# A change to a kernel

A Trainium2 kernel in Tile. Each change is traced through the code before it is run; then its result is given, and at the end why.

## The inputs

From the reference program:

~~~python
kernel_name = 'mk_decoder_postln_d1_seqx_r2_e6e1c2'
~~~

The reference program's inputs, by name, type and shape:

~~~text
x: float32 [16, 256, 512]
ctx_1024: float32 [16, 256, 512]
L0_attn_W_Iq: float32 [512, 128]
L0_attn_W_Ik: float32 [512, 128]
L0_attn_W_Iw: float32 [512, 4]
L0_attn_gate_bias: float32 [4]
L0_attn_head_bias: float32 [16]
L0_attn_W_q: float32 [512, 512]
L0_attn_W_k: float32 [512, 512]
L0_attn_W_v: float32 [512, 512]
L0_attn_W_gv: float32 [512, 512]
L0_attn_W_go: float32 [512, 512]
L0_attn_W_o: float32 [512, 512]
L0_attn_variance_ema: float32 []
L0_xattn_Wq: float32 [512, 512]
L0_xattn_Wkv: float32 [1024, 512]
L0_xattn_Wout: float32 [512, 512]
L0_xattn_lna_g: float32 [512]
L0_xattn_lna_b: float32 [512]
L0_xattn_lnb_g: float32 [32]
L0_xattn_lnb_b: float32 [32]
L0_xattn_Wqh: float32 [32, 32]
L0_xattn_bqh: float32 [32]
L0_xattn_Wkh: float32 [32, 32]
L0_xattn_bkh: float32 [32]
L0_xattn_Wvh: float32 [32, 32]
L0_xattn_bvh: float32 [32]
L0_xattn_theta: float32 []
L0_xattn_threshold: float32 []
L0_xattn_factor: float32 []
L0_xattn_temp: float32 []
L0_ffn_W_in: float32 [512, 2048]
L0_ffn_b_in: float32 [2048]
L0_ffn_W_out: float32 [2048, 512]
L0_ffn_b_out: float32 [512]
~~~

## The kernel

This version passes the check below. Parts that the changes do not touch are left out, as marked.

~~~python
import math
from contextlib import ExitStack
import numpy as np
import concourse.bass as bass
import concourse.tile as tile
from concourse import bass_isa, mybir
from concourse.masks import make_identity
from concourse._compat import with_exitstack
F32 = mybir.dt.float32
BF16 = mybir.dt.bfloat16
I32 = mybir.dt.int32
AF = mybir.ActivationFunctionType
ALU = mybir.AluOpType
AX = mybir.AxisListType
PSUM = bass.MemoryType.PSUM
DRAM = bass.MemoryType.DRAM
P = 128
B, T, C = 16, 256, 512
NTOK = B * T
NT = NTOK // P
H, HD, IH = 16, 32, 4
HPI = H // IH
KC = C // P
W0, W1 = 128, 256
SEG = W0 + W1
SEGS = ((0, W0), (W0, W1))
ES = 16
# ... lines 28 to 39 stand in the diff
TINY = 2.0**-126
LOW12 = -4096
class Kernel:
    def __init__(self, ctx, tc, ap):
        self.ctx, self.tc, self.nc, self.ap = ctx, tc, tc.nc, ap
        self.n = 0
    def pool(self, name, bufs=1, space=None, stack=None):
        kw = {"space": space} if space is not None else {}
        return (stack or self.ctx).enter_context(self.tc.tile_pool(name=name, bufs=bufs, **kw))
    def t(self, pool, shape, tag, dtype=F32, bufs=None):
        self.n += 1
        return pool.tile(list(shape), dtype, tag=tag, name=f"{tag}_{self.n}", bufs=bufs)
    def constants(self):
        nc, ap = self.nc, self.ap
# ... lines 54 to 88 stand in the diff
        v = self.nc.vector
        v.tensor_add(s, a, b)
        v.tensor_sub(t, s, a)
        v.tensor_sub(e, b, t)
        v.tensor_sub(t, s, t)
        v.tensor_sub(t, a, t)
# ... lines 95 to 99 left out
    def sigmoid(self, pool, z, out, n):
# ... lines 101 to 105 left out
        v.tensor_scalar(t, y, 1.4426950408889634, 0.5, op0=ALU.mult, op1=ALU.add)
        v.tensor_scalar(k, t, MAGIC, -MAGIC, op0=ALU.add, op1=ALU.add)
        v.tensor_tensor(t, k, t, op=ALU.is_gt)
        v.tensor_sub(k, k, t)
        v.scalar_tensor_tensor(y, k, -0.693359375, y, op0=ALU.mult, op1=ALU.add)
        v.scalar_tensor_tensor(y, k, 2.12194440e-4, y, op0=ALU.mult, op1=ALU.add)
        v.tensor_mul(r, y, y)
        v.tensor_scalar(p, y, 1.9875691500e-4, 1.3981999507e-3, op0=ALU.mult, op1=ALU.add)
# ... lines 114 to 134 left out
        v.tensor_scalar(p2, k, 126.0, TWO23, op0=ALU.add, op1=ALU.mult)
        v.tensor_mul(s, s, p2.bitcast(F32))
        v.tensor_scalar(s, s, 2.0, 1.0, op0=ALU.mult, op1=ALU.add)
        v.reciprocal(out, s)
    def gates(self):
        nc, ap = self.nc, self.ap
        v, g = nc.vector, nc.gpsimd
        NO = NT * IH
        self.wc = self.t(self.cp, [P, NO + H], "wc")
        self.w = self.wc[:, :NO].rearrange("p (n h) -> p n h", h=IH)
# ... lines 145 to 150 stand in the diff
                                ap["W_Iw"].rearrange("k h -> (k h)").partition_broadcast(P))
            c = self.t(p1, [P, 4 * NO], "c")
            s = self.t(p1, [P, 4 * NO], "s")
            bb = self.t(p1, [P, 4 * NO], "bb")
            t = self.t(p1, [P, 4 * NO], "t")
            v.memset(c, 0.0)
            KK = 8
            for k0 in range(0, C, KK):
                xs = self.x[:, :, k0 : k0 + KK].rearrange("p n k -> p k n")
                xh = self.t(p2, [P, KK, NT], "xh")
                xl = self.t(p2, [P, KK, NT], "xl")
                v.tensor_scalar(xh.bitcast(I32), xs.bitcast(I32), LOW12, None, op0=ALU.bitwise_and)
                g.tensor_sub(xl, xs, xh)
                wk = wb[:, k0 : k0 + KK, :]
                wh = self.t(p2, [P, KK, IH], "wh")
                wl = self.t(p2, [P, KK, IH], "wl")
                v.tensor_scalar(wh.bitcast(I32), wk.bitcast(I32), LOW12, None, op0=ALU.bitwise_and)
                g.tensor_sub(wl, wk, wh)
                shape = [P, KK, NT, IH]
                bx = lambda a: a.unsqueeze(3).to_broadcast(shape)
                bw = lambda a: a.unsqueeze(2).to_broadcast(shape)
                q1 = self.t(p2, shape, "q1")
                q2 = self.t(p2, shape, "q2")
                q3 = self.t(p2, shape, "q3")
# ... lines 175 to 180 left out
                for j in range(KK // 4):
                    sl = slice(j * 4 * NO, (j + 1) * 4 * NO)
                    v.tensor_add(s, c, q1f[:, sl])
# ... lines 184 to 186 left out
                    v.tensor_sub(bb, q1f[:, sl], bb)
                    v.tensor_add(bb, bb, q2f[:, sl])
                    v.tensor_add(bb, bb, t)
                    v.tensor_add(c, s, bb)
            z = self.t(p1, [P, NO + H], "z")
            c3 = c.rearrange("p (l m) -> p l m", l=4)
            v.tensor_add(t[:, 0:NO], c3[:, 0], c3[:, 1])
            v.tensor_add(s[:, 0:NO], c3[:, 2], c3[:, 3])
# ... lines 195 to 210 stand in the diff
            self.sp = self.pool("sel", 2, stack=st)
            self.ps = self.pool("ps1", 1, PSUM, stack=st)
            self.load_attention_weights(wp)
            top = self.t(wp, [P, 1], "top")
            few = self.t(wp, [P, 1], "few", I32)
            nc.vector.tensor_reduce(top, self.kscale, AX.X, ALU.max)
            nc.vector.tensor_scalar(few, top, 4.0 * SHORT, None, op0=ALU.is_le)
            flag = nc.values_load(few[0:1, 0:1], min_val=0, max_val=1)
            with self.tc.If(flag == 1) as cmp:
                self.attend_all(SHORT)
            with cmp.Else():
# ... lines 222 to 257 stand in the diff
        for n, name in enumerate(("W_Iq", "W_Ik", "W_q", "W_k", "W_v", "W_gv", "W_go", "W_o")):
            m = ap[name].shape[1]
            W[name] = self.t(wp, [P, KC, m], name)
            eng = nc.sync if n % 2 else nc.scalar
            eng.dma_start(W[name], ap[name].rearrange("(c p) m -> p c m", p=P))
        self.cos = self.t(wp, [P, T], "cos")
# ... lines 264 to 271 stand in the diff
        nc.vector.reciprocal(ema, ema)
        self.kscale = self.t(wp, [P, H], "kscale")
        nc.vector.tensor_mul(self.kscale, self.ch, self.ch)
# ... lines 275 to 295 stand in the diff
            return ps
# ... lines 297 to 307 stand in the diff
                v.tensor_mul(rot, ps, self.sin)
# ... lines 309 to 340 stand in the diff
            v.scalar_tensor_tensor(gate[:, o : o + w], gate[:, o : o + w], self.w[:, 2 * b + s, i : i + 1],
                                   self.causal[:, o : o + w], op0=ALU.mult, op1=ALU.mult)
# ... lines 343 to 463 stand in the diff
        ag = self.t(pool, [P, 2], "ln_a")
        nc.vector.bn_stats(st, x)
        nc.vector.bn_aggr(ag, st)
        nc.vector.tensor_scalar_add(ag[:, 1:2], ag[:, 1:2], EPS)
        nc.gpsimd.tensor_tensor(ag[:, 1:2], ag[:, 1:2], self.half_neg[:, 0:1], op=ALU.pow)
        nc.vector.tensor_scalar(out, x, ag[:, 0:1], ag[:, 1:2], op0=ALU.subtract, op1=ALU.mult)
# ... lines 470 to 475 stand in the diff
            self.ps = self.pool("ps2", 1, PSUM, stack=st)
            self.load_cross_weights()
            self.cross_rope()
            half = []
            for g in range(2):
                xg = self.t(self.wp, [P, C], f"xg{g}")
                for k in range(8):
                    b = 8 * g + k
                    eng = nc.sync if k % 2 else nc.scalar
                    eng.dma_start(xg[k * ES : (k + 1) * ES, :], self.x[0:ES, 2 * b, :])
                half.append(xg)
            cg = []
            for g in range(2):
                t = self.t(self.fp, [P, C], f"ya{g}")
                nc.sync.dma_start(t, ap["ctx"][g * P : (g + 1) * P, :])
                cg.append(t)
            y = self.focus([self.features(t, f"a{g}") for g, t in enumerate(half)], None, B * H * 32 * HD, "y")
            for n in range(NT):
                self.layer_norm(self.fp, self.x[:, n, :], self.x[:, n, :])
            ya = self.focus([self.features(t, f"a{g}") for g, t in enumerate(cg)], None, B * H * 32 * HD, "ya")
            o = self.focus(y, ya, B * H * T * HD, "y")
            for g in range(2):
                ps = self.t(self.ps, [P, C], "mm", bufs=2)
                for c in range(KC):
                    self.mm(ps, o[g][:, c, :], self.wout[:, c, :], c == 0, c == KC - 1)
                xg = half[g]
                v.tensor_add(xg, xg, ps)
                self.layer_norm(self.fp, xg, xg)
                for k in range(8):
                    b = 8 * g + k
                    eng = nc.sync if k % 2 else nc.scalar
                    eng.dma_start(self.x[0:ES, 2 * b, :], xg[k * ES : (k + 1) * ES, :])
    def load_cross_weights(self):
        nc, ap, wp = self.nc, self.ap, self.wp
        v, g = nc.vector, nc.gpsimd
        def load(name, shape, src, eng):
            t = self.t(wp, shape, name)
# ... lines 513 to 528 left out
        self.limit, self.factor = col("threshold", nc.scalar), col("factor", nc.sync)
# ... lines 530 to 533 left out
        for j in range(P // HD):
            sl = slice(j * HD, (j + 1) * HD)
# ... lines 536 to 543 left out
        for j in range(KC):
            blk = s4[:, j * 8 : (j + 1) * 8, :]
            g.affine_select(out=blk, in_=blk, pattern=[[-ES, 8], [0, ES]], compare_op=ALU.is_ge,
                            fill=0.0, base=0, channel_multiplier=1)
            g.affine_select(out=blk, in_=blk, pattern=[[ES, 8], [0, ES]], compare_op=ALU.is_ge,
                            fill=0.0, base=ES - 1, channel_multiplier=-1)
        self.other = self.t(wp, [P, KC, P], "other", BF16)
        v.tensor_scalar(self.other, same, -1.0, 1.0, op0=ALU.mult, op1=ALU.add)
        on, off, sc = (self.t(wp, [P, 1], n) for n in ("t_on", "t_off", "t_sc"))
# ... lines 553 to 555 left out
        v.scalar_tensor_tensor(sc, on, temp, off, op0=ALU.mult, op1=ALU.add)
        g.tensor_tensor(sc, sc, self.half_neg[:, 0:1], op=ALU.pow)
        v.scalar_tensor_tensor(sc, on, sc, off, op0=ALU.mult, op1=ALU.add)
# ... lines 559 to 562 left out
    def cross_rope(self):
        nc = self.nc
        v = nc.vector
        wp = self.wp
# ... lines 567 to 583 left out
        nc.gpsimd.iota(a, pattern=[[1, ES]], base=0, channel_multiplier=0, allow_small_or_imprecise_dtypes=True)
# ... lines 585 to 603 left out
        ps = self.t(self.ps, [P, KC, P], "tp", bufs=1)
# ... lines 605 to 609 left out
    def norm_features(self, x, tag):
        nc = self.nc
        v = nc.vector
        ps = self.t(self.ps, [P, P], "mm", bufs=2)
# ... lines 614 to 616 left out
        wide = lambda a: a.unsqueeze(1).to_broadcast([P, KC, P])
        v.tensor_sub(out, x, wide(ps))
        sq = self.t(self.fp, [P, KC, P], "sq", bufs=2)
        nc.scalar.activation(sq, out, AF.Square)
        ps = self.t(self.ps, [P, P], "mm", bufs=2)
# ... lines 622 to 624 left out
        nc.scalar.activation(r, ps, AF.Sqrt, bias=self.eps)
# ... lines 626 to 631 left out
    def norm_heads(self, x, gb):
        nc = self.nc
        v = nc.vector
        ps = self.t(self.ps, [P, KC, P], "mm", bufs=2)
# ... lines 636 to 638 left out
        sq = self.t(self.fp, [P, KC, P], "sq", bufs=2)
        nc.scalar.activation(sq, out, AF.Square)
        ps = self.t(self.ps, [P, KC, P], "mm", bufs=2)
        self.mm(ps, self.head_mean, sq)
        nc.scalar.activation(sq, ps, AF.Sqrt, bias=self.eps)
# ... lines 644 to 650 left out
        ps = self.t(self.ps, [P, KC, P], "mm", bufs=2)
# ... lines 652 to 666 left out
    def focus(self, xq, xkv, count, tag):
        nc = self.nc
        v = nc.vector
        part = self.t(self.fp, [P, 2], "part")
# ... lines 671 to 674 left out
        ps = self.t(self.ps, [P, 2], "mm", bufs=2)
        self.mm(ps, self.ones, part)
        diff, stop, go = (self.t(self.fp, [P, 1], n) for n in ("diff", "stop", "go"))
        v.tensor_reduce(diff, ps, AX.X, ALU.add)
        v.tensor_scalar_mul(diff, diff, 1.0 / count)
        v.scalar_tensor_tensor(stop, diff, self.factor, self.limit, op0=ALU.mult, op1=ALU.add)
# ... lines 681 to 689 left out
    def focus_tile(self, g, xq, xkv, kept, change):
# ... lines 691 to 698 left out
        vv = self.cross_product(self.wkv, C, nq, f"v{g}", False)
        yield True
        for it in range(3):
# ... lines 702 to 708 left out
            k, vv = lin["k"], lin["v"]
# ... lines 710 to 718 left out
            nmax = self.t(self.fp, [P, H], f"nmax{g}")
            total = self.t(self.fp, [P, H], f"total{g}")
            for j in range(HPI):
                sl = slice(j * HD, (j + 1) * HD)
# ... lines 723 to 729 left out
                for c in range(KC):
                    n = j * KC + c
                    nc.scalar.activation(p[:, n, :], ps[:, c, :], AF.Exp, bias=nmax[:, n : n + 1], scale=SCALE,
                                         accum_out=total[:, n : n + 1])
# ... lines 734 to 736 left out
            av = self.t(self.ps, [P, KC, P], "av", bufs=1)
            for j in range(HPI):
# ... lines 739 to 741 left out
                pT = self.t(self.fp, [P, KC, P], "pT", bufs=2)
                v.tensor_copy(pT, ps)
                for c in range(KC):
                    cols = slice(j * HD, (j + 1) * HD)
# ... lines 746 to 760 left out
        v.tensor_scalar(x, x, scale, MAGIC, op0=ALU.mult, op1=ALU.add)
# ... lines 762 to 768 left out
    def tensor_scales(self, pool, part, tag):
        nc = self.nc
        one, amax, scale, inv = (self.t(pool, [P, 1], tag + n) for n in ("one", "amax", "scale", "inv"))
# ... lines 772 to 775 left out
    def ffn_weights(self, fp, ps, wi, wo, inv_in, inv_out):
        nc, ap = self.nc, self.ap
        v = nc.vector
        with ExitStack() as s2:
            p2 = self.pool("wraw", 3, stack=s2)
            amax, scale = (self.t(p2, [P, 2 * NF], n, bufs=1) for n in ("w_amax", "w_scale"))
            for f in range(NF):
                rows = slice(f * P, (f + 1) * P)
                for n, name in enumerate(("W_in", "W_out")):
                    raw = self.t(p2, [P, C], name)
                    (nc.scalar if n else nc.sync).dma_start(raw, ap[name][rows, :])
                    one = slice(2 * f + n, 2 * f + n + 1)
# ... lines 788 to 797 left out
    def ffn(self, out):
        nc, ap = self.nc, self.ap
        v = nc.vector
        TB = 4
        NB = NT // TB
        with ExitStack() as st:
            fp = self.pool("ffn", 1, stack=st)
            ps = self.pool("ps3", 2, PSUM, stack=st)
            dram = self.pool("spill", 1, DRAM, stack=st)
# ... lines 807 to 819 left out
            xs, xi = self.tensor_scales(fp, xmax, "x")
# ... lines 821 to 823 left out
            with ExitStack() as s2:
                p2 = self.pool("up", 2, stack=s2)
                for b in range(NB):
                    xT = self.t(p2, [P, 2, KC, TB * P], "xT", BF16)
# ... lines 828 to 837 left out
                    sp = self.t(dram, [P, NF, TB * P], f"h{b}")
# ... lines 839 to 852 left out
            with ExitStack() as s2:
                p2 = self.pool("down", 3, stack=s2)
                for b in range(NB):
                    pd = [self.t(ps, [P, C], f"down{n}", bufs=1) for n in range(TB)]
                    Q = 4
                    for f0 in range(0, NF, Q):
# ... lines 859 to 865 left out
                        part = [self.t(p2, [P, Q, TB * P], f"part{k}", BF16, bufs=2) for k in range(3)]
# ... lines 867 to 870 left out
                        for n in range(TB):
                            for f in range(Q):
                                for k in range(3):
                                    self.mm(pd[n], part[k][:, f, n * P : (n + 1) * P], wo[:, f0 + f, :],
                                            f0 + f + k == 0, f0 + f + k == NF + 1)
                    for n in range(TB):
                        xs = self.x[:, b * TB + n, :]
                        y = self.t(p2, [P, C], "y")
                        v.tensor_add(y, pd[n], b_out)
                        nc.gpsimd.tensor_add(y, y, xs)
                        self.layer_norm(p2, y, y)
                        nc.sync.dma_start(out[(b * TB + n) * P : (b * TB + n + 1) * P, :], y)
def rope_tables():
    dim = HD
    f = np.float32
    ext = 131072 / 4096
    scaled = f(10000.0 * ext ** (dim / (dim - 2)))
    idx = np.arange(0, dim, 2, dtype=f) / f(dim)
    inv = f(1.0) / scaled ** idx
# ... lines 890 to 892 left out
    scale = f(1.0) + f(31.0) * ramp
    fr = np.arange(T, dtype=f)[:, None] / scale[None, :] * inv[None, :]
    emb = np.concatenate([fr, fr], axis=1)[:, ::2]
    pair = (np.arange(P) % HD) // 2
    a = np.ascontiguousarray(emb[:, pair].T)
    return np.cos(a).astype(f), np.sin(a).astype(f)
def swap_matrix():
    m = np.zeros((P, P), np.float32)
# ... lines 901 to 904 left out
def base_frequencies():
    mel = 2595.0 * np.log10(1.0 + 4000.0 / 200.0)
    lin = np.linspace(0.0, mel, HD // 2)
    fb = (200.0 * (10.0 ** (lin / 2595.0) - 1.0) / 1000.0).astype(np.float32)
    return np.ascontiguousarray(fb[(np.arange(P) % HD) // 2].reshape(P, 1))
@with_exitstack
# ... lines 911 to 917 stand in the diff
    k.ffn(out)
def layout(inputs):
    a = {n: np.asarray(v) for n, v in inputs.items()}
    attn = lambda n: a["L0_attn_" + n]
    xattn = lambda n: a["L0_xattn_" + n]
    ffn = lambda n: a["L0_ffn_" + n]
    row = lambda v: v.reshape(1, -1)
    per_head = lambda v: np.tile(v, P // HD).reshape(P, 1)
    def blocks(w):
        m = np.zeros((P, P), w.dtype)
# ... lines 928 to 934 stand in the diff
        r[n] = row(attn(n))
    for n in ("Wq", "Wkv", "Wout"):
        r[n] = xattn(n).T
    for n in "qkv":
        r[f"W{n}h"] = blocks(xattn(f"W{n}h"))
        r[f"b{n}h"] = per_head(xattn(f"b{n}h"))
    for n in ("lna_g", "lna_b"):
        r[n] = xattn(n).reshape(KC, P).T
# ... lines 943 to 946 left out
    r["W_in"], r["W_out"] = ffn("W_in").T, ffn("W_out")
    r["b_in"], r["b_out"] = ffn("b_in").reshape(NF, P).T, row(ffn("b_out"))
    r["c_swap"], r["c_fb"] = swap_matrix(), base_frequencies()
    r["c_cos"], r["c_sin"] = rope_tables()
    return {n: np.ascontiguousarray(v) for n, v in r.items()}
def kernel(**inputs):
# ... lines 953 to 956 left out
    for n, a in layout(inputs).items():
        arrays[f"in_{n}_dram"] = a
        ap[n] = nc.dram_tensor(f"in_{n}_dram", a.shape, mybir.dt.from_np(a.dtype), kind="ExternalInput").ap()
    out = nc.dram_tensor("out_0_dram", (NTOK, C), F32, kind="ExternalOutput").ap()
# ... lines 961 to 963 left out
    return r.results[0]["out_0_dram"].reshape(B, T, C)
~~~

## The check

Each version is built for the chip and then run in the instruction-level simulator with its race detector on. The run must end, and the outputs must be finite and agree with the reference within bounds. A version can fail by a data race, a semaphore race, a deadlock, NaN or inf, wrong values, a read of memory that it has not written, or a refusal by the build. The simulator fills memory that was never written with NaN and refuses most reads of bytes that still belong to an earlier tile. Tile gives a tile its slot at its first write; tiles of one tag take their slots in the order in which the code first writes them, while other ready work may be reordered; a deadlock over slots is found when the kernel is built.

## Change 1, to the kernel above

~~~diff
--- before.py
+++ after.py
@@ -28,12 +28,15 @@
 FF = 2048
 NF = FF // P
 EPS = 1e-5
-K_BASE, K_MIN, K_MAX = 256.0, 32.0, 512.0
+K_BASE, K_MIN = 256.0, 32.0
 SINK = 4
 MAGIC = 12582912.0
 TWO23 = 8388608.0
 NEG = -1.0e30
-LOGIT_MIN = -87.33
+BIG = 3.0e38
+FAR = 512.0
+RANK0 = 31
+TWO40 = 2.0**40
 SCALE = 1.0 / math.sqrt(HD)
 SHORT = 64
 EXP_LOW, EXP_HIGH = -87.8, 88.8
@@ -54,35 +57,61 @@
         cp = self.cp = self.pool("const")
         self.ident = self.t(cp, [P, P], "ident")
         make_identity(nc, self.ident)
+        self.ident_bf = self.t(cp, [P, P], "ident_bf", BF16)
+        nc.vector.tensor_copy(self.ident_bf, self.ident)
         self.neg_ident = self.t(cp, [P, P], "neg_ident", BF16)
         nc.vector.tensor_scalar_mul(self.neg_ident, self.ident, NEG)
-        self.causal = self.t(cp, [P, SEG], "causal")
-        nc.gpsimd.memset(self.causal, 1.0)
+        with ExitStack() as st:
+            self.key_constants(cp, self.pool("setup", stack=st))
+        self.seen = self.t(cp, [P, 2, HPI], "seen")
+        nc.gpsimd.iota(self.seen, pattern=[[P, 2], [0, HPI]], base=1, channel_multiplier=1,
+                       allow_small_or_imprecise_dtypes=True)
+        self.half_row = self.t(cp, [P, 2, HPI], "half_row")
         for i, (o, w) in enumerate(SEGS):
-            seg = self.causal[:, o : o + w]
+            nc.gpsimd.memset(self.half_row[:, i, :], w / 2)
+        self.half_neg = self.t(cp, [P, IH * HPI], "half_neg")
+        nc.gpsimd.memset(self.half_neg, -0.5)
+        self.swap = self.t(cp, [P, P], "swap")
+        nc.sync.dma_start(self.swap, ap["c_swap"])
+    def key_constants(self, cp, tp):
+        nc = self.nc
+        causal = self.causal = self.t(cp, [P, SEG], "causal")
+        nc.gpsimd.memset(causal, 1.0)
+        for i, (o, w) in enumerate(SEGS):
+            seg = causal[:, o : o + w]
             nc.gpsimd.affine_select(
                 out=seg, in_=seg, pattern=[[-1, w]], compare_op=ALU.is_ge,
                 fill=0.0, base=P * i, channel_multiplier=1,
             )
         self.shift = self.t(cp, [P, SEG], "shift")
-        nc.vector.tensor_scalar_add(self.shift, self.causal, -1.0)
+        nc.vector.tensor_scalar_add(self.shift, causal, -1.0)
         for o, _ in SEGS:
             nc.vector.scalar_tensor_tensor(
-                self.shift[:, o : o + SINK], self.causal[:, o : o + SINK], 2.0,
+                self.shift[:, o : o + SINK], causal[:, o : o + SINK], 2.0,
                 self.shift[:, o : o + SINK], op0=ALU.mult, op1=ALU.add,
             )
-        self.rank = self.t(cp, [P, W1], "rank")
-        nc.gpsimd.iota(self.rank, pattern=[[1, W1]], base=1, channel_multiplier=0,
+        self.rank = self.t(cp, [P, W1 - RANK0], "rank")
+        nc.gpsimd.iota(self.rank, pattern=[[1, W1 - RANK0]], base=RANK0 + 1, channel_multiplier=0,
                        allow_small_or_imprecise_dtypes=True)
-        self.seen = self.t(cp, [P, 2, HPI], "seen")
-        nc.gpsimd.iota(self.seen, pattern=[[P, 2], [0, HPI]], base=1, channel_multiplier=1,
-                       allow_small_or_imprecise_dtypes=True)
-        self.zeros = self.t(cp, [P, W1], "zeros")
-        nc.gpsimd.memset(self.zeros, 0.0)
-        self.half_neg = self.t(cp, [P, IH * HPI], "half_neg")
-        nc.gpsimd.memset(self.half_neg, -0.5)
-        self.swap = self.t(cp, [P, P], "swap")
-        nc.sync.dma_start(self.swap, ap["c_swap"])
+        self.far = self.t(cp, [P, P], "far", BF16)
+        nc.vector.tensor_scalar_mul(self.far, self.ident, -FAR)
+        full = self.t(tp, [P, 2, W1], "tie_f")
+        nc.gpsimd.memset(full, -0.5)
+        for n in range(2):
+            nc.gpsimd.affine_select(
+                out=full[:, n, :], in_=full[:, n, :], pattern=[[1, W1]], compare_op=ALU.is_ge,
+                fill=0.5, base=-P * n, channel_multiplier=-1,
+            )
+        self.order = self.t(cp, [P, 2, W1], "order", BF16)
+        nc.vector.tensor_copy(self.order, full)
+        self.one = self.t(cp, [1, P], "one", BF16)
+        nc.vector.memset(self.one, 1.0)
+        level = self.t(tp, [1, SEG], "tie_l")
+        for o, w in SEGS:
+            nc.gpsimd.iota(level[:, o : o + w], pattern=[[1, w]], base=1 - w // 2, channel_multiplier=0,
+                           allow_small_or_imprecise_dtypes=True)
+        self.level = self.t(cp, [1, SEG], "level", BF16)
+        nc.vector.tensor_copy(self.level, level)
     def rows(self, name, n):
         return self.ap[name].rearrange("a n -> (a n)").partition_broadcast(P)
     def two_sum(self, a, b, s, e, t):
@@ -145,6 +174,7 @@
         self.ch = self.wc[:, NO:]
         with ExitStack() as st:
             p1 = self.pool("g1", 1, stack=st)
+            self.load_x(p1, [self.sequence(b) for b in range(B)])
             p2 = self.pool("g2", 2, stack=st)
             wb = self.t(p1, [P, C, IH], "wb")
             nc.scalar.dma_start(wb.rearrange("p k h -> p (k h)"),
@@ -195,16 +225,18 @@
             v.tensor_add(z[:, 0:NO], t[:, 0:NO], s[:, 0:NO])
             nc.scalar.dma_start(z[:, NO:], self.rows("head_bias", H))
             self.sigmoid(p1, z, self.wc, NO + H)
-    def load_x(self):
-        nc = self.nc
-        self.xp = self.pool("x")
-        self.x = self.t(self.xp, [P, NT, C], "x")
-        src = self.ap["x"].rearrange("(n p) c -> p n c", p=P)
-        for i in range(0, NT, 2):
-            eng = nc.sync if i % 4 == 0 else nc.scalar
-            eng.dma_start(self.x[:, i : i + 2, :], src[:, i : i + 2, :])
+    def load_x(self, pool, src):
+        nc = self.nc
+        self.x = self.t(pool, [P, NT, C], "x")
+        for b in range(B):
+            eng = nc.scalar if b % 2 else nc.sync
+            eng.dma_start(self.x[:, 2 * b : 2 * b + 2, :], src[b])
+    def sequence(self, b):
+        return self.ap["x"].rearrange("(n p) c -> p n c", p=P)[:, 2 * b : 2 * b + 2, :]
     def attention(self):
         nc, ap = self.nc, self.ap
+        dram = self.pool("mid", 1, DRAM)
+        self.mid = [self.t(dram, [P, 2, C], f"mid{b}") for b in range(B)]
         with ExitStack() as st:
             wp = self.pool("w1", 1, stack=st)
             self.pj = self.pool("proj", 2, stack=st)
@@ -222,36 +254,67 @@
                 self.attend_all(W1)
     def attend_all(self, depth):
         self.depth = depth
-        units = [(b, i, j) for b in range(B) for i in range(IH) for j in range(HPI)]
-        proj, sel = {}, {}
-        proj[0] = self.project(0)
-        sel[0, 0] = self.importance(proj[0], 0, 0)
-        self.sort(sel[0, 0], 0, 1)
-        self.thresholds(sel[0, 0], 0)
-        heads = {}
-        for n in range(len(units) + 2):
-            if n < len(units):
-                b, i, j = units[n]
-                nb, ni = (b, i + 1) if i + 1 < IH else (b + 1, 0)
-                if nb < B and j == 0:
-                    if ni == 0:
-                        sel.pop((b - 1, IH - 1), None)
-                    sel[nb, ni] = self.importance(proj[nb], nb, ni)
-                heads[n] = self.choose(sel[b, i], i, j)
-                if nb < B:
-                    self.sort(sel[nb, ni], j, HPI)
-                    if j == HPI - 1:
-                        self.thresholds(sel[nb, ni], ni)
-                if i == 1 and j == 0 and b + 1 < B:
-                    proj[b + 1] = self.project(b + 1)
-            if 1 <= n <= len(units):
-                b, i, j = units[n - 1]
-                self.softmax(proj[b], heads[n - 1], i, j)
-            if n >= 2:
-                b, i, j = units[n - 2]
-                self.attend(proj[b], heads.pop(n - 2), i, j)
-                if (i, j) == (IH - 1, HPI - 1):
-                    self.out_projection(proj.pop(b), b)
+        units = [(b, i) for b in range(B) for i in range(IH)]
+        proj, sel, work = {0: {}}, {}, []
+        for step in self.project(0, proj[0]):
+            pass
+        for n in range(2):
+            sel[n] = self.importance(proj[0], *units[n])
+        for part in range(4):
+            self.sort(sel[0], part, 4)
+        self.scaled(sel[0])
+        def products(count):
+            for _ in range(count):
+                while work and next(work[0], None) is None:
+                    work.pop(0)
+        for n in range(len(units) + 1):
+            now, ahead, behind = sel.get(n), sel.get(n + 1), sel.get(n - 1)
+            b, i = units[n - 1]
+            if behind:
+                self.scores(proj[b], behind)
+            if now:
+                self.thresholds(now)
+            products(1)
+            if ahead:
+                self.sort(ahead, 0, 4)
+            if behind:
+                self.maxima(behind)
+            if now:
+                self.compare(now)
+            products(1)
+            if behind:
+                self.exponentials(behind)
+            if ahead:
+                self.sort(ahead, 1, 4)
+                self.scaled(ahead)
+            if behind:
+                self.normalise(behind)
+            if now:
+                self.limits(now)
+                for part in range(2):
+                    self.tied(now, part)
+            products(1)
+            if n + 2 < len(units):
+                sel[n + 2] = self.importance(proj[units[n + 2][0]], *units[n + 2])
+            if ahead:
+                self.sort(ahead, 2, 4)
+            if now:
+                for j in range(HPI):
+                    self.dropped(now, j)
+            products(1)
+            if behind:
+                self.attend(proj[b], behind)
+            if ahead:
+                self.sort(ahead, 3, 4)
+            if behind and i == IH - 1:
+                work.append(self.out_projection(proj.pop(b), b))
+            if n % IH == 0 and n // IH + 1 < B:
+                proj[n // IH + 1] = {}
+                work.append(self.project(n // IH + 1, proj[n // IH + 1]))
+            if n % IH:
+                products(4)
+            sel.pop(n - 1, None)
+        products(1000)
     def load_attention_weights(self, wp):
         nc, ap = self.nc, self.ap
         W = self.W = {}
@@ -264,8 +327,9 @@
         self.sin = self.t(wp, [P, T], "sin")
         nc.sync.dma_start(self.cos, ap["c_cos"])
         nc.sync.dma_start(self.sin, ap["c_sin"])
-        self.bias = self.t(wp, [P, IH], "bias")
-        nc.sync.dma_start(self.bias, self.rows("gate_bias", IH))
+        self.neg_bias = self.t(wp, [P, IH], "neg_bias")
+        nc.sync.dma_start(self.neg_bias, self.rows("gate_bias", IH))
+        nc.vector.tensor_scalar_mul(self.neg_bias, self.neg_bias, -1.0)
         ema = self.t(wp, [P, 1], "ema")
         nc.sync.dma_start(ema, self.rows("variance_ema", 1))
         nc.vector.tensor_scalar_max(ema, ema, 1e-6)
@@ -275,21 +339,12 @@
         nc.vector.tensor_scalar(self.kscale, self.kscale, ema, K_BASE, op0=ALU.mult, op1=ALU.mult)
     def mm(self, out, lhsT, rhs, start=True, stop=True):
         self.nc.tensor.matmul(out, lhsT, rhs, start=start, stop=stop)
-    def transposed(self, pool, tag, tiles, bufs=None):
-        nc = self.nc
-        out = self.t(pool, [P, KC, P * len(tiles)], tag, bufs=bufs)
-        for c in range(KC):
-            ps = self.t(self.ps, [P, P * len(tiles)], "mm", bufs=2)
-            for k, n in enumerate(tiles):
-                nc.tensor.transpose(ps[:, k * P : (k + 1) * P], self.x[:, n, c * P : (c + 1) * P], self.ident)
-            nc.scalar.copy(out[:, c, :], ps)
-        return out
-    def project(self, b):
+    def project(self, b, r):
         nc, W = self.nc, self.W
         v, g = nc.vector, nc.gpsimd
-        r = {}
-        xT = self.transposed(self.pj, "xT", (2 * b, 2 * b + 1), bufs=1)
-        def product(name, c, width=P):
+        xT = self.t(self.pj, [P, KC, T], "xT", bufs=1)
+        nc.sync.dma_start(xT, self.ap["xT"].rearrange("(c p) n -> p c n", p=P)[:, :, b * T : (b + 1) * T])
+        def product(name, c):
             ps = self.t(self.ps, [P, T], "mm", bufs=2)
             for k in range(KC):
                 self.mm(ps, W[name][:, k, c * P : (c + 1) * P], xT[:, k, :], k == 0, k == KC - 1)
@@ -297,11 +352,13 @@
         for name in ("Iq", "Ik"):
             r[name] = self.t(self.pj, [P, T], name)
             nc.scalar.copy(r[name], product("W_" + name, 0))
-        for name in ("q", "k"):
-            r[name] = self.t(self.pj, [P, KC, T], name + "T")
-            for c in range(KC):
+            yield True
+        r["q"], r["k"] = (self.t(self.pj, [P, KC, T], n) for n in ("qT", "kT"))
+        for c in range(KC):
+            for name in ("q", "k"):
                 raw = self.t(self.pj, [P, T], "raw")
                 nc.scalar.copy(raw, product("W_" + name, c))
+                yield True
                 ps = self.t(self.ps, [P, T], "mm", bufs=2)
                 self.mm(ps, self.swap, raw)
                 rot = self.t(self.pj, [P, T], "rot")
@@ -309,32 +366,36 @@
                 g.tensor_mul(raw, raw, self.cos)
                 g.tensor_add(r[name][:, c, :], raw, rot)
         r["v"] = self.t(self.pj, [P, 2, C], "v")
+        r["go"] = self.t(self.pj, [P, KC, T], "goT")
+        gates = []
         for i in range(2):
-            pg = self.t(self.ps, [P, C], "mm", bufs=2)
-            pv = self.t(self.ps, [P, C], "mm", bufs=2)
-            for name, ps in (("W_gv", pg), ("W_v", pv)):
-                for k in range(KC):
-                    self.mm(ps, xT[:, k, i * P : (i + 1) * P], W[name][:, k, :], k == 0, k == KC - 1)
-            gate = self.t(self.pj, [P, C], "gate", bufs=1)
-            nc.scalar.activation(gate, pg, AF.Sigmoid)
-            v.tensor_mul(r["v"][:, i, :], pv, gate)
-        r["go"] = self.t(self.pj, [P, KC, T], "goT")
+            ps = self.t(self.ps, [P, C], "mm", bufs=2)
+            for k in range(KC):
+                self.mm(ps, xT[:, k, i * P : (i + 1) * P], W["W_gv"][:, k, :], k == 0, k == KC - 1)
+            gate = self.t(self.pj, [P, C], "gate", bufs=1) if i == 0 else r["go"][:, 0:2, :].rearrange("p c t -> p (c t)")
+            gates.append(gate)
+            nc.scalar.activation(gate, ps, AF.Sigmoid)
+            yield True
+        for i in range(2):
+            ps = self.t(self.ps, [P, C], "mm", bufs=2)
+            for k in range(KC):
+                self.mm(ps, xT[:, k, i * P : (i + 1) * P], W["W_v"][:, k, :], k == 0, k == KC - 1)
+            v.tensor_mul(r["v"][:, i, :], ps, gates[i])
+            yield True
         for c in range(KC):
             nc.scalar.activation(r["go"][:, c, :], product("W_go", c), AF.Sigmoid)
-        return r
+            yield True
     def importance(self, pj, b, i):
         nc = self.nc
         v = nc.vector
         h = slice(i * HD, (i + 1) * HD)
-        ps = self.t(self.ps, [P, SEG], "sc", bufs=4)
-        gate = self.t(self.sp, [P, SEG], "gate", bufs=1)
+        ps = self.t(self.ps, [P, SEG], "mm", bufs=2)
         for s, (o, w) in enumerate(SEGS):
             self.mm(ps[:, o : o + w], pj["Iq"][h, s * P : (s + 1) * P], pj["Ik"][h, 0:w])
-        v.tensor_scalar(gate, ps, self.bias[:, i : i + 1], LOGIT_MIN, op0=ALU.add, op1=ALU.max)
-        nc.scalar.activation(gate, gate, AF.Exp, scale=-1.0)
-        v.tensor_scalar_add(gate, gate, 1.0)
+        gate = self.t(self.sp, [P, SEG], "gate", bufs=1)
+        nc.scalar.activation(gate, ps, AF.Exp, bias=self.neg_bias[:, i : i + 1], scale=-1.0)
+        v.tensor_scalar(gate, gate, BIG, 1.0, op0=ALU.min, op1=ALU.add)
         v.reciprocal(gate, gate)
-        var = self.t(self.sp, [P, 2], "var")
         stats = self.t(self.sp, [P, 2, 6], "stats")
         agg = self.t(self.sp, [P, 2, 2], "agg")
         for s, (o, w) in enumerate(SEGS):
@@ -343,121 +404,149 @@
             v.bn_stats(stats[:, s, :], gate[:, o : o + w])
             v.bn_aggr(agg[:, s, :], stats[:, s, :])
         sq = self.t(self.sp, [P, 1], "sq")
-        v.tensor_mul(sq, agg[:, 0, 0:1], agg[:, 0, 0:1])
-        v.tensor_scalar_mul(sq, sq, 0.25)
-        v.scalar_tensor_tensor(var[:, 0:1], agg[:, 0, 1:2], 0.5, sq, op0=ALU.mult, op1=ALU.add)
-        v.tensor_copy(var[:, 1:2], agg[:, 1, 1:2])
+        v.tensor_scalar(sq, agg[:, 0, 0:1], agg[:, 0, 0:1], 0.25, op0=ALU.mult, op1=ALU.mult)
+        v.scalar_tensor_tensor(agg[:, 0, 1:2], agg[:, 0, 1:2], 0.5, sq, op0=ALU.mult, op1=ALU.add)
         u = self.t(self.sp, [P, SEG], "u")
-        nc.gpsimd.tensor_scalar(u, gate, TINY, 1.0, op0=ALU.max, op1=ALU.mult)
-        nc.gpsimd.tensor_add(u, u, self.shift)
-        return dict(u=u, var=var, sorted=self.t(self.sp, [P, SEG], "sorted"),
+        nc.gpsimd.tensor_add(u, gate, self.shift)
+        return dict(i=i, u=u, var=agg[:, :, 1], sorted=[self.t(self.sp, [P, min(w, self.depth)], f"sorted{s}")
+                                                        for s, (o, w) in enumerate(SEGS)],
                     rest=self.t(self.sp, [P, SEG], "rest", bufs=1))
+    def scaled(self, sel):
+        vv = sel["vv"] = self.t(self.sp, [P, HPI, SEG], "vv", bufs=1)
+        for j in range(HPI):
+            h = sel["i"] * HPI + j
+            self.nc.gpsimd.tensor_scalar(vv[:, j, :], sel["u"], self.ch[:, h : h + 1], TINY, op0=ALU.mult, op1=ALU.max)
     def sort(self, sel, part, parts):
         v = self.nc.vector
-        for o, w in SEGS:
+        for (o, w), list_ in zip(SEGS, sel["sorted"]):
             last = min(w, self.depth) // 8
             n = last // parts
             for r in range(part * n, (part + 1) * n):
                 src = (sel["u"] if r == 0 else sel["rest"])[:, o : o + w]
-                top = sel["sorted"][:, o + 8 * r : o + 8 * r + 8]
+                top = list_[:, 8 * r : 8 * r + 8]
                 v.max(top, src)
                 if r + 1 < last:
                     v.match_replace(sel["rest"][:, o : o + w], top, src, -4.0)
-    def thresholds(self, sel, i):
+    def thresholds(self, sel):
         v = self.nc.vector
         shape = [P, 2, HPI]
-        k = sel["k"] = self.t(self.sp, shape, "k")
-        r = self.t(self.sp, shape, "kr")
-        up = self.t(self.sp, shape, "kup")
-        v.tensor_mul(k, sel["var"].unsqueeze(2).to_broadcast(shape),
-                     self.kscale[:, i * HPI : (i + 1) * HPI].unsqueeze(1).to_broadcast(shape))
-        v.tensor_scalar_min(k, k, K_MAX)
-        v.tensor_scalar_add(r, k, TWO23)
-        v.tensor_scalar_add(r, r, -TWO23)
+        heads = slice(sel["i"] * HPI, (sel["i"] + 1) * HPI)
+        per_row = lambda a: a.unsqueeze(1).to_broadcast(shape)
+        k, r, up, thr = (self.t(self.sp, shape, n) for n in ("k", "kr", "kup", "thr"))
+        v.tensor_mul(k, sel["var"].unsqueeze(2).to_broadcast(shape), per_row(self.kscale[:, heads]))
+        v.tensor_scalar(r, k, TWO23, -TWO23, op0=ALU.add, op1=ALU.add)
         v.tensor_tensor(up, r, k, op=ALU.is_gt)
         v.tensor_sub(k, r, up)
         v.tensor_scalar_max(k, k, K_MIN)
+        for s, (o, w) in enumerate(SEGS):
+            n = min(w, self.depth) - RANK0
+            wide = [P, HPI, n]
+            hit = self.t(self.sp, wide, f"hit{s}", bufs=1)
+            v.tensor_tensor(hit, self.rank[:, 0:n].unsqueeze(1).to_broadcast(wide),
+                            k[:, s, :].unsqueeze(2).to_broadcast(wide), op=ALU.is_equal)
+            v.tensor_mul(hit, hit, sel["sorted"][s][:, RANK0:].unsqueeze(1).to_broadcast(wide))
+            v.tensor_reduce(thr[:, s, :], hit, AX.X, ALU.add)
+        v.tensor_mul(thr, thr, per_row(self.ch[:, heads]))
+        v.tensor_scalar(thr, thr, TINY, -TWO40, op0=ALU.max, op1=ALU.mult)
         v.tensor_tensor(k, k, self.seen, op=ALU.min)
-    def choose(self, sel, i, j):
-        nc = self.nc
-        v, g = nc.vector, nc.gpsimd
-        h = i * HPI + j
-        ch = self.ch[:, h : h + 1]
-        vv = self.t(self.sp, [P, SEG], "vv")
-        g.tensor_scalar(vv, sel["u"], ch, TINY, op0=ALU.mult, op1=ALU.max)
-        thr = self.t(self.sp, [P, 2], "thr")
-        cnt = self.t(self.sp, [P, 2], "cnt")
-        junk = self.t(self.sp, [P, W1], "junk", bufs=1)
+        v.tensor_sub(k, k, self.half_row)
+        sel["k"], sel["thr"] = k, thr
+    def compare(self, sel):
+        sign = sel["sign"] = self.t(self.sp, [P, HPI, SEG], "sign", BF16)
+        total = sel["signs"] = self.t(self.sp, [P, 2, HPI], "signs")
+        for j in range(HPI):
+            for s, (o, w) in enumerate(SEGS):
+                self.nc.scalar.activation(sign[:, j, o : o + w], sel["vv"][:, j, o : o + w], AF.Sign,
+                                          bias=sel["thr"][:, s, j : j + 1], scale=TWO40,
+                                          accum_out=total[:, s, j : j + 1])
+    def limits(self, sel):
+        v = self.nc.vector
+        sel["limit"] = self.t(self.sp, [P, 2, HPI], "limit")
+        v.scalar_tensor_tensor(sel["limit"], sel["signs"], 0.5, sel["k"], op0=ALU.mult, op1=ALU.subtract)
+    def tied(self, sel, part):
+        nc = self.nc
+        if part == 0:
+            sel["off"] = self.t(self.sp, [P, HPI, SEG], "off", BF16, bufs=1)
+        ps = self.t(self.ps, [P, 2, SEG], "w", BF16, bufs=2)
+        for k in range(2):
+            for n in range(3):
+                nc.tensor.transpose(ps[:, k, n * P : (n + 1) * P], sel["sign"][:, 2 * part + k, n * P : (n + 1) * P],
+                                    self.ident_bf)
+        nc.scalar.activation(sel["off"][:, 2 * part : 2 * part + 2, :], ps, AF.Square)
+    def dropped(self, sel, j):
+        nc = self.nc
+        if j == 0:
+            sel["drop"] = self.t(self.sp, [P, HPI, SEG], "drop", BF16)
+        ps = self.t(self.ps, [P, SEG], "w", bufs=2)
+        off = sel["off"][:, j, :]
+        self.mm(ps, self.far, sel["sign"][:, j, :], True, False)
+        self.mm(ps, self.one, self.level, False, False)
+        self.mm(ps[:, 0:P], off[:, 0:P], self.order[:, 0, 0:P], False, False)
+        self.mm(ps[:, P:SEG], off[:, P : 2 * P], self.order[:, 0, :], False, False)
+        self.mm(ps[:, P:SEG], off[:, 2 * P : SEG], self.order[:, 1, :], False, True)
         for s, (o, w) in enumerate(SEGS):
-            n = min(w, self.depth)
-            v.scalar_tensor_tensor(junk[:, 0:n], self.rank[:, 0:n], sel["k"][:, s, j : j + 1],
-                                   sel["sorted"][:, o : o + n], op0=ALU.is_equal, op1=ALU.mult,
-                                   accum_out=thr[:, s : s + 1])
-        v.tensor_scalar(thr, thr, ch, TINY, op0=ALU.mult, op1=ALU.max)
-        low = self.t(self.sp, [P, SEG], "low", BF16)
-        eq = self.t(self.sp, [P, SEG], "eq")
-        cum = self.t(self.sp, [P, SEG], "cum")
-        need = self.t(self.sp, [P, 2], "need")
-        late = self.t(self.sp, [P, SEG], "late", BF16)
+            nc.scalar.activation(sel["drop"][:, j, o : o + w], ps[:, o : o + w], AF.Relu,
+                                 bias=sel["limit"][:, s, j : j + 1])
+    def scores(self, pj, sel):
+        i = sel["i"]
+        ps = sel["sc"] = self.t(self.ps, [P, HPI, C], "sc", bufs=1)
+        for j in range(HPI):
+            self.mm(ps[:, j, 0:SEG], self.neg_ident, sel["drop"][:, j, :], True, False)
         for s, (o, w) in enumerate(SEGS):
-            sl = slice(o, o + w)
-            v.tensor_scalar(low[:, sl], vv[:, sl], thr[:, s : s + 1], None, op0=ALU.is_lt, op1=ALU.add,
-                            accum_out=cnt[:, s : s + 1])
-            v.tensor_scalar(eq[:, sl], vv[:, sl], thr[:, s : s + 1], None, op0=ALU.is_equal)
-            v.tensor_tensor_scan(cum[:, sl], eq[:, sl], self.zeros[:, 0:w], 0.0, op0=ALU.add, op1=ALU.add)
-            v.scalar_tensor_tensor(need[:, s : s + 1], cnt[:, s : s + 1], float(-w), cum[:, o + w - 1 : o + w],
-                                   op0=ALU.add, op1=ALU.add)
-            v.tensor_add(need[:, s : s + 1], need[:, s : s + 1], sel["k"][:, s, j : j + 1])
-            v.scalar_tensor_tensor(late[:, sl], cum[:, sl], need[:, s : s + 1], eq[:, sl],
-                                   op0=ALU.is_gt, op1=ALU.mult)
-        return dict(low=low, late=late)
-    def softmax(self, pj, hd, i, j):
-        nc = self.nc
-        v, g = nc.vector, nc.gpsimd
-        d = slice(j * HD, (j + 1) * HD)
-        ps = self.t(self.ps, [P, SEG], "sc", bufs=4)
-        self.mm(ps, self.neg_ident, hd["low"], True, False)
-        self.mm(ps, self.neg_ident, hd["late"], False, False)
+            for j in range(HPI):
+                d = slice(j * HD, (j + 1) * HD)
+                self.mm(ps[:, j, o : o + w], pj["q"][d, i, s * P : (s + 1) * P], pj["k"][d, i, 0:w], False, s == 1)
+    def maxima(self, sel):
+        v = self.nc.vector
+        nmax = sel["nmax"] = self.t(self.sp, [P, 2, HPI], "nmax")
         for s, (o, w) in enumerate(SEGS):
-            self.mm(ps[:, o : o + w], pj["q"][d, i, s * P : (s + 1) * P], pj["k"][d, i, 0:w], False, s == 1)
-        nmax = self.t(self.sp, [P, 2], "nmax")
-        total = self.t(self.sp, [P, 2], "total")
-        pr = hd["p"] = self.t(self.sp, [P, SEG], "p")
-        for s, (o, w) in enumerate(SEGS):
-            v.tensor_reduce(nmax[:, s : s + 1], ps[:, o : o + w], AX.X, ALU.max)
+            v.tensor_reduce(nmax[:, s, :], sel["sc"][:, :, o : o + w], AX.X, ALU.max)
         v.tensor_scalar_mul(nmax, nmax, -SCALE)
-        for s, (o, w) in enumerate(SEGS):
-            nc.scalar.activation(pr[:, o : o + w], ps[:, o : o + w], AF.Exp, bias=nmax[:, s : s + 1], scale=SCALE,
-                                 accum_out=total[:, s : s + 1])
-        v.reciprocal(total, total)
-        for s, (o, w) in enumerate(SEGS):
-            g.tensor_scalar(pr[:, o : o + w], pr[:, o : o + w], total[:, s : s + 1], 1.0, op0=ALU.mult, op1=ALU.mult)
-    def attend(self, pj, hd, i, j):
-        nc = self.nc
-        ps = self.t(self.ps, [P, SEG], "tp", bufs=1)
-        for n in range(3):
-            nc.tensor.transpose(ps[:, n * P : (n + 1) * P], hd["p"][:, n * P : (n + 1) * P], self.ident)
-        pT = self.t(self.sp, [P, SEG], "pT")
-        nc.scalar.copy(pT, ps)
-        if j == 0:
-            pj["psav"] = self.t(self.ps, [P, T], "av", bufs=1)
-            if i == 0:
-                pj["av"] = self.t(self.pj, [P, KC, T], "avT", bufs=1)
-        av = pj["psav"]
-        d = slice(j * HD, (j + 1) * HD)
-        cols = slice((i * HPI + j) * HD, (i * HPI + j + 1) * HD)
-        self.mm(av[d, :], pj["v"][:, 0, cols], pT[:, 0:T], True, False)
-        self.mm(av[d, P:T], pj["v"][:, 1, cols], pT[:, T:SEG], False, True)
-        if j == HPI - 1:
-            nc.vector.tensor_mul(pj["av"][:, i, :], av, pj["go"][:, i, :])
+    def exponentials(self, sel):
+        p = sel["p"] = self.t(self.sp, [P, HPI, SEG], "p", bufs=1)
+        total = sel["total"] = self.t(self.sp, [P, 2, HPI], "total")
+        for j in range(HPI):
+            for s, (o, w) in enumerate(SEGS):
+                self.nc.scalar.activation(p[:, j, o : o + w], sel["sc"][:, j, o : o + w], AF.Exp,
+                                          bias=sel["nmax"][:, s, j : j + 1], scale=SCALE,
+                                          accum_out=total[:, s, j : j + 1])
+    def normalise(self, sel):
+        self.nc.vector.reciprocal(sel["total"], sel["total"])
+        for j in range(HPI):
+            for s, (o, w) in enumerate(SEGS):
+                part = sel["p"][:, j, o : o + w]
+                self.nc.gpsimd.tensor_scalar(part, part, sel["total"][:, s, j : j + 1], 1.0, op0=ALU.mult, op1=ALU.mult)
+    def attend(self, pj, sel):
+        nc, i = self.nc, sel["i"]
+        pT = self.t(self.sp, [P, HPI, SEG], "pT", bufs=1)
+        for j in range(HPI):
+            ps = self.t(self.ps, [P, SEG], "w", bufs=2)
+            for n in range(3):
+                nc.tensor.transpose(ps[:, n * P : (n + 1) * P], sel["p"][:, j, n * P : (n + 1) * P], self.ident)
+            nc.scalar.copy(pT[:, j, :], ps)
+        av = self.t(self.ps, [P, T], "w", bufs=2)
+        for part in range(2):
+            for j in range(HPI):
+                d = slice(j * HD, (j + 1) * HD)
+                cols = slice((i * HPI + j) * HD, (i * HPI + j + 1) * HD)
+                if part == 0:
+                    self.mm(av[d, :], pj["v"][:, 0, cols], pT[:, j, 0:T], True, False)
+                else:
+                    self.mm(av[d, P:T], pj["v"][:, 1, cols], pT[:, j, T:SEG], False, True)
+        if i == 0:
+            pj["av"] = self.t(self.pj, [P, KC, T], "avT", bufs=1)
+        nc.vector.tensor_mul(pj["av"][:, i, :], av, pj["go"][:, i, :])
     def out_projection(self, pj, b):
+        xs = self.t(self.pj, [P, 2, C], "xs", bufs=1)
+        self.nc.sync.dma_start(xs, self.sequence(b))
         for s in range(2):
             ps = self.t(self.ps, [P, C], "mm", bufs=2)
             for k in range(KC):
                 self.mm(ps, pj["av"][:, k, s * P : (s + 1) * P], self.W["W_o"][:, k, :], k == 0, k == KC - 1)
-            xs = self.x[:, 2 * b + s, :]
-            self.nc.vector.tensor_add(xs, xs, ps)
-            self.layer_norm(self.sp, xs, xs)
+            self.nc.vector.tensor_add(xs[:, s, :], xs[:, s, :], ps)
+            self.layer_norm(self.sp, xs[:, s, :], xs[:, s, :])
+            yield True
+        self.nc.sync.dma_start(self.mid[b], xs)
     def layer_norm(self, pool, out, x):
         nc = self.nc
         st = self.t(pool, [P, 6], "ln_s")
@@ -470,6 +559,7 @@
     def cross(self):
         nc, ap = self.nc, self.ap
         v = nc.vector
+        self.load_x(self.pool("x"), self.mid)
         with ExitStack() as st:
             self.wp = self.pool("w2", 1, stack=st)
             self.fp = self.pool("f2", 1, stack=st)
@@ -911,7 +1001,6 @@
 def kernel_body(ctx, tc, ap, out):
     k = Kernel(ctx, tc, ap)
     k.constants()
-    k.load_x()
     k.gates()
     k.attention()
     k.cross()
@@ -928,7 +1017,7 @@
         for i in range(0, P, HD):
             m[i : i + HD, i : i + HD] = w.T
         return m
-    r = {"x": a["x"].reshape(NTOK, C), "ctx": a["ctx_1024"][:, :ES].reshape(B * ES, C)}
+    r = {"x": a["x"].reshape(NTOK, C), "xT": a["x"].reshape(NTOK, C).T, "ctx": a["ctx_1024"][:, :ES].reshape(B * ES, C)}
     for n in ("W_Iq", "W_Ik", "W_Iw", "W_q", "W_k", "W_v", "W_gv", "W_go", "W_o"):
         r[n] = attn(n)
     for n in ("gate_bias", "head_bias", "variance_ema"):
~~~

### Trace

1. The hunks, in order.
 - Names: `K_MAX` and `LOGIT_MIN` go; `BIG`, `FAR`, `RANK0`, `TWO40` come.
 - Constants: `ident_bf`, `far`, `order`, `one`, `level`, `half_row`; `rank` shrinks to 225 columns; `zeros` goes; a short-lived pool "setup" appears.
 - `gates`/`load_x`: x lives in `p1`, and is reloaded from DRAM tiles `mid{b}` in `cross`.
 - `attend_all`: units become (b, i), with generators in `work`.
 - `project`: reads a new `xT` input, and a view of `goT` serves as the second gate.
 - `importance`, `scaled`, `sort`, `thresholds`: four heads together, `sorted0`/`sorted1`, `vv`, `hit`.
 - `compare`, `limits`, `tied`, `dropped` replace the scan. PSUM tags are "mm", "w", "sc".
 - `scores` to `attend`, then `out_projection` to `mid`.
 - `layout` adds `xT`.

2. PSUM space. "mm" is at most `[P, C]` F32, 2 KiB, two slots: 2 banks. "w" is at most 1536 B (`[P, 2, SEG]` BF16 or `[P, SEG]` F32), two slots: 2 banks. "sc" is `[P, HPI, C]`, 8 KiB, one slot: 4 banks. The sum is 8, exactly the eight that exist. Each `ps[:, j, 0:SEG]` begins on its own bank, so no matmul crosses one.

3. SBUF space in attention. Weights: 6 × 8 KiB, 2 × 2 KiB, two 1 KiB tables, about 54 KiB. proj: 4+2+2+8+8+2+2+8+8+2+4+4 = 54 KiB. sel: about 47 KiB plus small tiles (`vv` 6, `p` 6, `pT` 6, `sign` 6, `drop` 6, `hit` 5, `off` 3). Constants are about 9 KiB. The total is near 166 KiB against 208, so the margin is wide.

4. Is the new tie rule the old one? Let G, L and N = G+L be keys above, below and not equal to the threshold. `level` is (c+1) − w/2. `order` is −0.5 where `c - P*n - p >= 0`, else 0.5. Summed over untied keys it gives −N≤c + N/2. The bank therefore holds −512·sign + ties≤c − w/2 + N/2. The bias is `0.5*signs - (k - w/2)` = (G−L)/2 − k + w/2. The sum is −512·sign + ties≤c + G − k.
 - sign 0: positive exactly when ties≤c > k − G. The old `need` was L − w + T + k = k − G, with the same `is_gt`.
 - sign +1: ties≤c + G ≤ 256, so the value is negative and Relu gives 0.
 - sign −1: at least 512 − 256, so positive.
 Times `NEG` this masks; 768 × 1e30 is finite. Integers to 256 and halves are exact in BF16, so the rule is preserved.

5. Segment indices. Transposes n = 0, 1, 2 carry segment 0, segment 1 keys 0–127 and keys 128–255. The products use `order[:, 0, 0:P]` into 0:P, then `order[:, 0, :]` and `order[:, 1, :]` into P:SEG. They match.

6. Is equality exact through ACT? `vv` = max(u·ch, TINY) and `thr` = max(sorted·ch, TINY)·(−2^40), with `scale=TWO40`. The Trainium skill on ScalarE gives the affine as one fused multiply-add with a single rounding. A power-of-two scaling is exact, so equal operands give 0, and near ones stay clear of subnormals.

7. Ranks. `n = min(w, depth) - RANK0` is 33/33 at depth 64 and 97/225 at 256. `sorted[s][:, RANK0:]` has the same length, and rank starts at 32 = `K_MIN`. A k beyond the list hits nothing, so thr becomes TINY; then `min(k, seen)` bounds it, so dropping `K_MAX` changes nothing. Sort parts are 2, 4 or 8 rounds, and the four parts cover the whole list.

8. Does the missing TINY floor on the gate matter? Masked keys still get −1, and unmasked ones at least 0. After `ALU.max` with TINY both versions meet. Exp without the old clamp can overflow only when −(logit) passes about 88; `min` with BIG then repairs the divisor. Ordinary logits do not get there, but the input scale is unseen, so a small doubt stays.

9. Slots with one buffer.
 - `rest`: written and finished for unit n+1 inside iteration n.
 - `vv`: `compare(now)` reads vv[n] before `scaled(ahead)` writes vv[n+1].
 - `off`, `p`, `pT`, `sc`: written and read inside one iteration.
 - Two buffers: u[n+2] is written after u[n]'s last read. agg[n] is last read in `thresholds(n)`, before `importance(n+2)`. sorted[n+2] is first written in iteration n+1, after sorted[n]'s last read. `drop` spans two iterations and has two slots.

10. Generator trips. `project` yields 2+8+2+2+4 = 18 times. project(1) is appended at n=0 and gets 8 calls at n=1, 8 at n=2 and its last 3 at n=3. `importance(4)` in iteration 2 needs Iq and Ik, done by the second call. `scores` at n=5 needs q and k, done by n=3. Middle trip: at n=4 out_projection(0), then project(2), are appended. In iteration 5 calls 1 and 2 run the out projection, call 3 stores `mid[0]` and enters project(2), which gets 6 calls in iteration 5, 8 at n=6 and its last 5 at n=7. Last: n=64 appends out_projection(15), and `products(1000)` drains it.

11. `avT` has one slot. `attend` for (1, 0) writes it in iteration 5 after the fourth `products(1)`; the products reading the old one were issued by call 2. No slot cycle follows.

12. Could the gate view of `goT` be overwritten too early? `gates[1]` is read by `v.tensor_mul(r["v"][:, i, :], ps, gates[i])`, and `go[:, 0]` is written only afterwards in code. Tile tracks that overlap and orders the write.

13. PSUM bits. In `attend`, `av[d, :]` with start covers quadrant j only, and `av[d, P:T]` with start False adds in the same quadrant. The Trainium skill on PSUM clears bits per bank × quadrant, so the four heads do not disturb each other. In `dropped`, one start on the whole 384 columns precedes all adds. In `scores`, each bank has its start first, and the row tiles j write different banks. The K=1 product sits between full-height ones in one bank; the skill's collision is for different row tiles of one tiling mode, and it also has matmuls complete in program order.

14. Operand legality. The BF16 transposes write a BF16 PSUM tile of even, aligned runs. GpSimd touches only SBUF (`vv`, `u`, `p`). VectorE ops take at most one PSUM input. The four-bank read in `maxima` is allowed by the skill's note that one instruction may read several banks.

15. `mid`: both branches of the If write all 16 tiles through out_projection, and `cross` loads them afterwards; Tile orders the DRAM read. `self.x` has no reader in the printed attention code once `p1` closes. Left-out lines could name `zeros` or `transposed`; none printed does.

16. No fault was met. The riskiest new access is the reuse of `avT` around the deferred out projection, closed by out_projection being appended ahead of the next `project`. Remaining doubts are Exp overflow and DRAM tiles first written inside a branch. The forecast is a pass.

Verdict before the run: it passes the check (chance of passing: 83 in 100).

### Result

The version produced NaN or inf.

~~~text
NonfiniteError: dt.float32@mm_567_2440_set:[[384, 128], [1, 384]]_acted has 4088 nonfinite elements, 8.317057291666668%
~~~

## Trying a fix

Step 8. Tile `mm_567`, 128 × 384, is the F32 `ps` of `importance`; "acted" is its `AF.Exp`, with 4088 of 49152 results nonfinite. `BIG` comes after the refused write, so the `LOGIT_MIN` bound must precede `AF.Exp`, on the sum with the bias.

~~~diff
--- before.py
+++ after.py
@@ -34,5 +34,5 @@
 TWO23 = 8388608.0
 NEG = -1.0e30
-BIG = 3.0e38
+LOGIT_MIN = -87.33
 FAR = 512.0
 RANK0 = 31
@@ -394,6 +394,7 @@
             self.mm(ps[:, o : o + w], pj["Iq"][h, s * P : (s + 1) * P], pj["Ik"][h, 0:w])
         gate = self.t(self.sp, [P, SEG], "gate", bufs=1)
-        nc.scalar.activation(gate, ps, AF.Exp, bias=self.neg_bias[:, i : i + 1], scale=-1.0)
-        v.tensor_scalar(gate, gate, BIG, 1.0, op0=ALU.min, op1=ALU.add)
+        v.tensor_scalar(gate, ps, self.neg_bias[:, i : i + 1], LOGIT_MIN, op0=ALU.subtract, op1=ALU.max)
+        nc.scalar.activation(gate, gate, AF.Exp, scale=-1.0)
+        v.tensor_scalar_add(gate, gate, 1.0)
         v.reciprocal(gate, gate)
         stats = self.t(self.sp, [P, 2, 6], "stats")
~~~

Subtracting `neg_bias` restores the old sum, and the bound keeps the exponent at 87.33 or less, where the exponential is about 8.5e37 and its reciprocal stays just above `TINY`. No tile or PSUM space is added. `ps` has one input from PSUM, as before. The first stop came early in attention, so the new tie products, the deferred projections and the `mid` reload are still unproven; they recount well, which leaves a moderate risk. Chance of passing: 84 in 100.

The patched version passed the check.

The run confirms that bounding the argument of `AF.Exp` removes the nonfinite result, and that nothing behind it fails the check; the patched version was not run on a chip. The patch cures the fault. It gives up the Exp taken straight from `ps` with its bias, and the fused min and add, for one more VectorE instruction. The rest of the change stays, and no other printed line needs mending.

## Why change 1 failed

The deciding rule is the check's: outputs must be finite, and "NaN or inf" fails. The message shows it applied to an intermediate result too, so a cap one instruction later does not help. Before the change, `ALU.max` with `LOGIT_MIN` kept the argument of Exp at 87.33 or less.

On a chip the arithmetic points to no harm (not run): if min turns inf into 3.0e38, the reciprocal is about 3.3e-39, and after the head scale `max` with `TINY` absorbs such values.

The trace in hindsight. Step 8 reached the right line and closed it wrongly. It accepted that "`min` with BIG then repairs the divisor", and added "Ordinary logits do not get there" with nothing printed to support it; the 4088 nonfinite results show it false for the checked input. The repair argument concerns the final value, while the check also judges values on the way.

The diff showed this. The removed line had the bound, set just under fp32 overflow, ahead of Exp. The new `BIG = 3.0e38` has a use only if Exp returns something larger, so the edit itself expects results at the very edge of fp32 or beyond.

Step 16's "No fault was met" and its forecast of a pass were false. It kept the overflow as a leftover doubt, yet named the `avT` reuse as the riskiest access. The doubt should have ranked first; the patched version passes with the `avT` lines untouched.

To carry over. When a change moves a clamp from the argument of an Exp to its result, evaluate the Exp at the extreme argument: if that result overflows, a check that rejects inf on the way fails even if the next instruction caps it.
